# A change to a kernel

A Trainium2 kernel in raw Bass. Each change is traced through the code before it is run; then its result is given, and at the end why.

## The inputs

From the reference program:

~~~python
kernel_name = 'mk_conv_seq_d1_conv_nchw256_136b67'
_drawn_inputs = setup_inputs
def setup_inputs(seed: int = 0):
    np.random.seed(seed)
    _w = jnp.asarray
    def _rec_inputs():
        import jax
        import jax.numpy as jnp
        _gk = jax.random.key(seed)
        x = -0.0002928 + 1 * jax.random.normal(jax.random.fold_in(_gk, 1), (4, 256, 64, 64), jnp.float32)
        return x
    x = _rec_inputs()
    def _L0_conv_setup():
        import jax, jax.numpy as jnp
        import numpy as np
        B, C, H, W = (4, 256, 64, 64)
        CK = C // 8
        key = jax.random.key(seed)
        ks = jax.random.split(key, 9)
        s = 0.02
        return {'x': jax.random.normal(ks[0], (B, C, H, W), dtype=jnp.float32), 'Wq': jax.random.normal(ks[1], (CK, C), dtype=jnp.float32) * s, 'bq': jnp.zeros((CK,), dtype=jnp.float32), 'Wk': jax.random.normal(ks[2], (CK, C), dtype=jnp.float32) * s, 'bk': jnp.zeros((CK,), dtype=jnp.float32), 'Wv': jax.random.normal(ks[3], (C, C), dtype=jnp.float32) * s, 'bv': jnp.zeros((C,), dtype=jnp.float32), 'gamma': jnp.asarray(0.01, dtype=jnp.float32), 'Wf': jax.random.normal(ks[4], (C, 2 * C), dtype=jnp.float32) * s, 'bf': jnp.zeros((C,), dtype=jnp.float32)}
    _L0_conv_all = _L0_conv_setup()
    _L0_conv_in = {k: v for k, v in _L0_conv_all.items() if k in ('Wq', 'bq', 'Wk', 'bk', 'Wv', 'bv', 'gamma', 'Wf', 'bf', )}
    del _L0_conv_all
    return {
        "x": x,
        "L0_conv_Wq": _L0_conv_in["Wq"],
        "L0_conv_bq": _L0_conv_in["bq"],
        "L0_conv_Wk": _L0_conv_in["Wk"],
        "L0_conv_bk": _L0_conv_in["bk"],
        "L0_conv_Wv": _L0_conv_in["Wv"],
        "L0_conv_bv": _L0_conv_in["bv"],
        "L0_conv_gamma": _L0_conv_in["gamma"],
        "L0_conv_Wf": _L0_conv_in["Wf"],
        "L0_conv_bf": _L0_conv_in["bf"],
    }
def setup_inputs(seed=0):
    import zlib
    import numpy as np
    out = dict(_drawn_inputs(seed))
    spreads = {'L0_conv_bq': (0.0, 2.0),
     'L0_conv_bk': (0.0, 2.0),
     'L0_conv_bv': (0.0, 2.0),
     'L0_conv_bf': (0.0, 0.1)}
    factors = {'L0_conv_Wq': 25.934, 'L0_conv_Wk': 25.584, 'L0_conv_Wv': 25.517}
    for name, (base, spread) in spreads.items():
        noise = np.random.default_rng([zlib.crc32(name.encode()), seed]).standard_normal(out[name].shape)
        drawn = base * np.exp(spread * noise) if base else spread * noise
        out[name] = jnp.asarray(drawn.astype(out[name].dtype))
    for name, factor in factors.items():
        out[name] = (out[name] * factor).astype(out[name].dtype)
    return out
~~~

## The kernel

This version passes the check below. Parts that the changes do not touch are left out, as marked.

~~~python
import concourse.bass as bass
from concourse import mybir
from contextlib import ExitStack
F32 = mybir.dt.float32
F32R = mybir.dt.float32r
ALU = mybir.AluOpType
ACT = mybir.ActivationFunctionType
AX_X = mybir.AxisListType.X
P = 128
W = 512
def attention_conv(nc, x, wkqT, wv, wf1T, wf2T, vectors, out):
    IMAGES, C_IN, N = x.shape
    CK = wkqT.shape[1] // 2
    VECTORS = vectors.shape[1]
    KT = C_IN // P
    CHUNKS = N // W
    JT = N // P
    JC = W // P
    I = 256
    BLOCKS = N // I
    IT = I // P
    JQ = 4
    QUADS = JT // JQ
    STEPS = BLOCKS * QUADS
    SLOTS = 12
    AHEAD = 12
    HALVES = 2 * STEPS
    BANKS = 4
    CV = C_IN + 2
    LATE = CHUNKS - 2
    OUTS = 3
    R3 = 3 * CK
    SQ = 32
    GROUPS = P // SQ
    CT = C_IN // SQ
    LANDED = 16 * GROUPS
    SCALE = float(CK) ** -0.5
    assert C_IN == KT * P == 2 * P and R3 == 96 and CHUNKS == 8 and BLOCKS == 16 and QUADS == 8 and OUTS == 3
    BETWEEN = {2: 8, 3: 9, 4: 10, 5: 11}
    MADE = {q: k for k, q in enumerate((0, 1, 8, 2, 9, 3, 10, 4, 11, 5, 6, 7))}
    USES = [len(range(r, BLOCKS, OUTS)) for r in range(OUTS)]
    x_v = x.rearrange("b (k p) n -> b p k n", p=P)
    out_v = out.rearrange("b (c q) n -> b q c n", q=SQ)
    conv_d = nc.dram_tensor("conv_d", (IMAGES, C_IN, N), F32, kind="Internal").ap()
    conv_v = conv_d.rearrange("b (k p) n -> b p k n", p=P)
    conv_q = conv_d.rearrange("b (c q) n -> b q c n", q=SQ)
    with ExitStack() as ctx:
        def sb(name, shape, dt):
            return ctx.enter_context(nc.sbuf_tensor(name, shape, dt))
        def sem(name):
            return ctx.enter_context(nc.semaphore(name))
        keys = sb("keys", [R3, N], F32R)
        queries = sb("queries", [R3, N], F32R)
        val_hi = sb("val_hi", [P, JT, CV], F32R)
        val_lo = sb("val_lo", [P, JT, C_IN], F32R)
        raw = sb("raw", [P, SLOTS, JQ, I], F32)
        hi = sb("hi", [P, 2, JQ * I], F32R)
        lo = sb("lo", [P, 2, JQ * I], F32R)
        xf = sb("xf", [P, 2, KT, W], F32)
# ... lines 60 to 64 left out
        top_m = sb("top_m", [P, OUTS, I], F32)
# ... lines 66 to 79 left out
        kq_rest = sb("kq_rest", [P, W], F32)
        q_raw = sb("q_raw", [P, W], F32)
        bkkqq = sb("bkkqq", [P, 1], F32)
        vec = sb("vec", [P, VECTORS], F32)
        bias = sb("bias", [P, KT], F32)
        bv_c, bf_c, gam = vec[:, 0:KT], vec[:, KT:2 * KT], vec[:, 2 * KT:2 * KT + 1]
# ... lines 86 to 91 left out
        ps_s = ctx.enter_context(nc.psum_tensor("ps_s", [P, BANKS, 2, I], F32))
        ps_p = ctx.enter_context(nc.psum_tensor("ps_p", [P, 2, W], F32))
        ps_o = ctx.enter_context(nc.psum_tensor("ps_o", [P, 2, W], F32))
        wkq_loaded, wvf_loaded, wf2_loaded = sem("wkq_loaded"), sem("wvf_loaded"), sem("wf2_loaded")
        vec_loaded = sem("vec_loaded")
        wkq_hi_done, wf2_hi_done, wvf_hi_done = sem("wkq_hi_done"), sem("wf2_hi_done"), sem("wvf_hi_done")
        wkq_split, wf2_split, wvf_split = sem("wkq_split"), sem("wf2_split"), sem("wvf_split")
        wvf_ready, id_zeroed, id_made, ones_done = sem("wvf_ready"), sem("id_zeroed"), sem("id_made"), sem("ones_done")
        x_loaded = [sem(f"x_loaded{i}") for i in range(2)]
        x_hi_done, x_split = sem("x_hi_done"), sem("x_split")
        kq_ready, bkq_spread = sem("kq_ready"), sem("bkq_spread")
        k_rest_done, q_rest_done, k_copied, q_copied = sem("k_rest_done"), sem("q_rest_done"), sem("k_copied"), sem("q_copied")
        q_raw_done, q_rounded = sem("q_raw_done"), sem("q_rounded")
        kq_seen, wkq_zeroed = sem("kq_seen"), sem("wkq_zeroed")
        k_hi_done, q_hi_done, k_out, q_out = sem("k_hi_done"), sem("q_hi_done"), sem("k_out"), sem("q_out")
        conv_ready, conv_done = sem("conv_ready"), sem("conv_done")
# ... lines 108 to 113 left out
        m_done, sub0_half, sub0_done, hi0_half = sem("m_done"), sem("sub0_half"), sem("sub0_done"), sem("hi0_half")
        sub_done, hi_done, p_done, lo_done, pv_done = (
            sem("sub_done"), sem("hi_done"), sem("p_done"), sem("lo_done"), sem("pv_done"))
# ... lines 117 to 121 left out
        def span(c):
            return slice(c * W, (c + 1) * W)
        def snap(eng, value):
            return value if isinstance(value, int) else eng.snap(value)
        def store_piece(queue, b, n, i, g):
            at = n * I + i * P + g * SQ
            queue.dma_start(out_v[bass.ds(b, 1), :, :, at:at + SQ].rearrange("b q c n -> q (b c) n"),
                            result[g * SQ:(g + 1) * SQ, n % OUTS, :, i * SQ:(i + 1) * SQ]).then_inc(
                                stored[n % OUTS], 16)
        def images(eng, project, attend, finish_last):
            def project_image(b, first):
                for c in range(CHUNKS):
                    project(b, c, first)
            def attend_image(b, last_image):
                attend(b, 0, 0, last_image)
                with eng.Fori(0, 4) as t:
                    for k in range(1, 4):
                        attend(b, t * 3 + k, k % 3, last_image)
                for n in range(13, BLOCKS):
                    attend(b, n, n % 3, last_image)
# ... lines 142 to 149 left out
        def _(sp):
            def load_x(b, c):
                sp.dma_start(xf[:, c % 2], x_v[bass.ds(b, 1), :, :, span(c)].rearrange(
                    "b p k n -> p (b k) n")).then_inc(x_loaded[c % 2], 16)
            def store_conv(b, c):
                for ot in range(KT):
                    sp.wait_ge(conv_done, b * (2 * CHUNKS) + (2 * c + ot + 1))
                    sp.dma_start(conv_v[bass.ds(b, 1), :, ot, span(c)].rearrange("b p n -> p (b n)"),
                                 conv_st[:, ot]).then_inc(conv_stored[ot], 16)
            def load_conv(b, n):
                sp.wait_ge(stored[n % OUTS], b * (LANDED * IT * USES[n % OUTS]) + LANDED * IT * (n // OUTS + 1))
                for i in range(IT):
                    for g in range(GROUPS):
                        at = n * I + i * P + g * SQ
                        sp.dma_start(result[g * SQ:(g + 1) * SQ, n % OUTS, :, i * SQ:(i + 1) * SQ], conv_q[
                            bass.ds(b, 1), :, :, at:at + SQ].rearrange(
                            "b q c n -> q (b c) n")).then_inc(conv_loaded[n % OUTS], 16)
            def store(b, n):
                sp.wait_ge(finished, b * BLOCKS + (n + 1))
                for i in range(IT):
                    for g in range(GROUPS):
                        store_piece(sp, b, n, i, g)
            def store_last(b, n):
                for i in range(IT):
                    sp.wait_ge(half_finished, i + 1)
                    for g in range(GROUPS if i == 0 else GROUPS // 2):
                        store_piece(sp, b, n, i, g)
            def project_image(b, first):
                for c in range(CHUNKS):
                    if c + 2 < CHUNKS and (c > 0 or first):
                        sp.wait_ge(x_split, b * CHUNKS + (c + 1))
                        load_x(b, c + 2)
                    store_conv(b, c)
# ... lines 183 to 200 left out
                        load_conv(b, n + OUTS)
            for i in range(OUTS):
                sp.sem_inc(stored[i], LANDED * IT)
            load_x(0, 0)
            sp.dma_start(vec[:], vectors).then_inc(vec_loaded, 16)
            sp.dma_start(wf2_raw, wf2T.rearrange("(k p) n -> p k n", p=P)).then_inc(wf2_loaded, 16)
            sp.dma_start(wv_raw, wv.rearrange("(k p) n -> p k n", p=P)).then_inc(wvf_loaded, 16)
            sp.dma_start(wf1_raw, wf1T.rearrange("(k p) n -> p k n", p=P)).then_inc(wvf_loaded, 16)
            load_x(0, 1)
            project_image(0, True)
# ... lines 211 to 217 left out
        def _(pe):
# ... lines 219 to 230 left out
            def warm_up():
                pe.wait_ge(id_made, 1)
                for _ in range(12):
                    nc.tensor.matmul(ps_s[:, 0, 0, 0:P], ident[:], ident[:], start=True, stop=True)
            def product3(dst, a_hi, a_lo, b_hi, b_lo, halfway=None, hi_first=False):
                terms = [(a, b, k) for k in range(KT) for a, b in ((a_hi, b_hi), (a_hi, b_lo), (a_lo, b_hi))]
                if hi_first:
                    terms = ([(a, b_hi, k) for k in range(KT) for a in (a_hi, a_lo)]
                             + [(a_hi, b_lo, k) for k in range(KT)])
                for i, (a, b, k) in enumerate(terms):
                    if i == (KT * 2 if hi_first else len(terms) // 2) and halfway:
                        halfway()
                    last = nc.tensor.matmul(dst, a(k), b(k), start=(i == 0), stop=(i == len(terms) - 1))
                return last
            def x_hi(c):
                return hi[:, c % 2].rearrange("p (k n) -> p k n", k=KT)
            def x_lo(c):
                return lo[:, c % 2].rearrange("p (k n) -> p k n", k=KT)
            def scores(base, made, jq, n):
                for half in range(2):
                    h = 2 * made + half
                    if h >= BANKS:
                        pe.wait_ge(max_done, base + (h - BANKS + 1))
                    for jl in range(2):
                        j = jq * JQ + 2 * half + jl
                        last = nc.tensor.matmul(ps_s[:, h % BANKS, jl], keys[:, j * P:(j + 1) * P],
                                                queries[:, bass.ds(n * I, I)], start=True, stop=True)
                    last.then_inc(s_ready, 1)
            def project(b, c, first):
                C = snap(pe, b * CHUNKS + c)
                start = first and c == 0
                finishing = not first and c == 0
                last_chunk = c == CHUNKS - 1
                def project_kq(c, C):
                    pe.wait_ge(x_hi_done, C + 1)
                    for k in range(KT):
                        nc.tensor.matmul(ps_p[:, 0], wkq_both[:, k].rearrange("p u r c -> p (u r c)"), x_hi(c)[:, k, :],
                                         start=(k == 0), stop=False)
                    pe.wait_ge(x_split, C + 1)
                    for k in range(KT):
                        last = nc.tensor.matmul(ps_p[:, 0], wkq_high[:, k].rearrange("p u r c -> p (u r c)"),
                                                x_lo(c)[:, k, :], start=False, stop=(k == KT - 1))
                    last.then_inc(kq_ready, 1)
                def convolve(dst, ot, halfway=None):
                    product3(dst, lambda k: wf2_hi[:, k, ot * P:(ot + 1) * P],
                             lambda k: wf2_lo[:, k, ot * P:(ot + 1) * P],
                             lambda k: x_hi(c)[:, k, :], lambda k: x_lo(c)[:, k, :], halfway).then_inc(conv_ready, 1)
                def project_values(j):
                    if j % 2 == 0:
                        pe.wait_ge(v_free, C * 2 + (j // 2 + 1))
                    last = product3(ps_o[:, j // 2, (j % 2) * C_IN:(j % 2 + 1) * C_IN],
                                    lambda k: x_hi(c)[:, k, j * P:(j + 1) * P], lambda k: x_lo(c)[:, k, j * P:(j + 1) * P],
                                    lambda k: wvf_hi[:, k], lambda k: wvf_lo[:, k])
                    if j % 2:
                        last.then_inc(v_ready, 1)
                def early_scores(q):
                    scores(b * HALVES, MADE[q], q % QUADS, q // QUADS)
                if last_chunk:
                    pe.wait_ge(k_out, C + 1)
                    pe.wait_ge(k_copied, C + 1)
                    early_scores(c)
                    for j in range(JC):
                        project_values(j)
                    pe.wait_ge(q_raw_done, b * (CHUNKS - LATE) + (CHUNKS - LATE))
                    convolve(ps_p[:, 0], 0)
                    pe.wait_ge(conv_done, C * 2)
# ... lines 297 to 341 left out
            def attend(b, n, r, last_image):
                B = snap(pe, b * BLOCKS + n)
                Q = snap(pe, B * QUADS)
                H = snap(pe, Q * 2)
# ... lines 346 to 360 left out
                def values(t, i, v, p, width, opens, closes, tiles=range(JQ)):
                    for jl in tiles:
                        j = t * JQ + jl
                        last = nc.tensor.matmul(ps_o[:, i, 0:width], p[:, t % 2, jl * I + i * P:jl * I + (i + 1) * P],
                                                v[:, j, 0:width], start=opens and jl == 0, stop=closes and jl == JQ - 1,
                                                skip_group_check=True)
                    return last
                def lead(t, i):
                    if t == 0:
                        pe.wait_ge(o_scaled, B * IT + (i + 1 - IT))
                    values(t, i, val_hi, hi, CV, t == 0, False)
                    values(t, i, val_lo, hi, C_IN, False, False)
                def trail(t, i):
                    last = values(t, i, val_hi, lo, CV, False, t == QUADS - 1)
                    if i == IT - 1:
                        last.then_inc(pv_done, 1)
                    elif t == QUADS - 1:
                        last.then_inc(o_half_ready, 1)
                def lead_first():
                    pe.wait_ge(hi0_half, b + 1)
                    for two in (range(0, 2), range(2, JQ)):
                        if two[0]:
                            pe.wait_ge(hi_done, Q + 1)
                        for i in range(IT):
                            if two[0] == 0:
                                pe.wait_ge(v_free, b * (2 * CHUNKS) + (2 * CHUNKS + 1 + i))
                            values(0, i, val_hi, hi, CV, True, False, two)
                            values(0, i, val_lo, hi, C_IN, False, False, two)
                for t in range(QUADS):
                    if first and t == 2:
                        pe.wait_ge(q_out, b * CHUNKS + CHUNKS)
                        pe.wait_ge(q_copied, b * CHUNKS + CHUNKS)
                    if first and t == 0:
                        scores_ahead(t)
# ... lines 395 to 421 left out
        def _(act):
# ... lines 423 to 425 left out
            act.wait_ge(wkq_loaded, 16)
            nc.scalar.activation(wkq_high[:, :, :, 0], wkq_pair, ACT.Copy).then_inc(wkq_hi_done, 1)
            nc.scalar.activation(wkq_both[:, :, :, 0], wkq_pair, ACT.Copy).then_inc(wkq_hi_done, 1)
            def split_x(b, c):
                act.wait_ge(x_loaded[c % 2], b * (8 * CHUNKS) + 16 * (c // 2 + 1))
                nc.scalar.activation(hi[:, c % 2], xf[:, c % 2].rearrange("p k n -> p (k n)"),
                                     ACT.Copy).then_inc(x_hi_done, 1)
            def keep_scores(base, made, slot, folded=False):
                for half in range(2):
                    act.wait_ge(max_done if folded else s_ready, base + (2 * made + half + 1))
                    nc.scalar.activation(raw[:, slot, 2 * half:2 * half + 2], ps_s[:, (2 * made + half) % BANKS],
                                         ACT.Copy).then_inc(raw_done, 1)
            def project(b, c, first):
                C = snap(act, b * CHUNKS + c)
# ... lines 440 to 442 left out
                def kq_hi(c, C):
                    act.wait_ge(kq_ready, C + 1)
                    nc.scalar.activation(keys[0:CK, span(c)], ps_p[0:CK, 0], ACT.Identity,
                                         bias=bkkqq[0:CK]).then_inc(k_hi_done, 1)
                    if c < LATE:
                        nc.scalar.activation(queries[2 * CK:R3, span(c)], ps_p[2 * CK:R3, 0], ACT.Identity,
                                             bias=bkkqq[2 * CK:R3]).then_inc(q_hi_done, 1)
                    else:
                        act.wait_ge(q_out, C)
                        nc.scalar.activation(q_raw[2 * CK:P], ps_p[2 * CK:P, 0], ACT.Identity,
                                             bias=bkkqq[2 * CK:P]).then_inc(q_raw_done, 1)
                def conv_out(src, ot, C=C):
                    act.wait_ge(conv_ready, C * 2 + (ot + 1))
                    if not start:
                        act.wait_ge(conv_stored[ot], C * 16)
                    nc.scalar.activation(conv_st[:, ot], src, ACT.Identity, bias=bias[:, ot:ot + 1]).then_inc(conv_done, 1)
                def values_out(h):
                    act.wait_ge(v_ready, C * 2 + (h + 1))
                    nc.scalar.activation(val_hi[:, c * JC + 2 * h:c * JC + 2 * h + 2, 0:C_IN],
                                         ps_o[:, h].rearrange("p (j c) -> p j c", j=2), ACT.Copy).then_inc(v_hi_done, 1)
                def early_scores(q):
                    keep_scores(b * HALVES, MADE[q], q, last_chunk)
                if last_chunk:
# ... lines 466 to 472 left out
                    nc.scalar.activation(hi[:, 0, 0:2 * I], raw[:, 0, 0:2].rearrange("p j i -> p (j i)"), ACT.Exp,
                                         scale=SCALE).then_inc(hi0_half, 1)
                    act.wait_ge(sub0_done, b + 1)
                    nc.scalar.activation(hi[:, 0, 2 * I:4 * I], raw[:, 0, 2:4].rearrange("p j i -> p (j i)"), ACT.Exp,
                                         scale=SCALE).then_inc(hi_done, 1)
                    act.wait_ge(conv_done, C * 2 + 2)
                    exponential(b * STEPS, 0, 0)
                    return
                if start:
                    split_x(0, 0)
                    act.wait_ge(wf2_loaded, 16)
                    nc.scalar.activation(wf2_hi[:], wf2_raw, ACT.Copy).then_inc(wf2_hi_done, 1)
                    act.wait_ge(vec_loaded, 16)
                    act.wait_ge(bkq_spread, 1)
                kq_hi(c, C)
                if start:
                    act.wait_ge(wvf_ready, 1)
                    nc.scalar.activation(wvf_hi[:], ps_o[:, :, 0:C_IN], ACT.Copy, scale=gam).then_inc(wvf_hi_done, 1)
                    act.wait_ge(wvf_split, 1)
                if finishing:
                    act.wait_ge(pv_done, b * STEPS)
                elif not start:
# ... lines 495 to 501 left out
                if c == CHUNKS - 2:
                    kq_hi(c + 1, C + 1)
                    early_scores(c)
                else:
                    conv_out(ps_p[:, 1], 1)
                    early_scores(c)
            def exponential_hi(t, slot):
                nc.scalar.activation(hi[:, t % 2], raw[:, slot].rearrange("p j i -> p (j i)"), ACT.Exp,
                                     scale=SCALE).then_inc(hi_done, 1)
            def exponential(Q, t, slot):
                if not (isinstance(Q, int) and Q + t == 0):
                    act.wait_ge(lo_done, Q + t)
                nc.scalar.activation(ps_p[:].rearrange("p h n -> p (h n)"), raw[:, slot].rearrange("p j i -> p (j i)"),
                                     ACT.Exp, scale=SCALE).then_inc(p_done, 1)
            def attend(b, n, r, last_image):
                B = snap(act, b * BLOCKS + n)
                Q = snap(act, B * QUADS)
                H = snap(act, Q * 2)
# ... lines 520 to 534 left out
            def finish_last(b):
                act.wait_ge(half_finished, IT)
                for g in range(GROUPS // 2, GROUPS):
                    store_piece(act, b - 1, BLOCKS - 1, IT - 1, g)
            images(act, project, attend, finish_last)
        @block.vector
        def _(dve):
# ... lines 542 to 546 left out
            def spread_bkq():
                dve.wait_ge(vec_loaded, 16)
                nc.vector.memset(bkkqq[R3:P], 0.0)
                nc.vector.tensor_copy(bkkqq[0:CK], bkq[0:CK])
                last = nc.vector.tensor_copy(bkkqq[2 * CK:R3], bkq[CK:2 * CK])
                last.then_inc(bkq_spread, 1)
            def setup_wf2():
                dve.wait_ge(wf2_hi_done, 1)
                nc.vector.tensor_tensor(wf2_lo[:], wf2_raw, wf2_hi[:].bitcast(F32), ALU.subtract).then_inc(wf2_split, 1)
            def setup_values():
                dve.wait_ge(wvf_hi_done, 1)
                nc.vector.scalar_tensor_tensor(wvf_lo[:], ps_o[:, :, 0:C_IN], gam, wvf_hi[:].bitcast(F32),
                                               ALU.mult, ALU.subtract)
                nc.vector.scalar_tensor_tensor(bias[:], ps_s[:, 0, 0:KT, 0], gam, bf_c, ALU.mult, ALU.add).then_inc(wvf_split, 1)
            dve.sem_inc(v_free, 2)
            def split_x(C, c):
                dve.wait_ge(x_hi_done, C + 1)
                nc.vector.tensor_tensor(lo[:, c % 2], xf[:, c % 2].rearrange("p k n -> p (k n)"), hi[:, c % 2].bitcast(F32),
                                        ALU.subtract).then_inc(x_split, 1)
            def fold_scores(base, made, old, new, halves=(0, 1), at_once=False):
                for half in halves:
                    h = 2 * made + half
                    scores = ps_s[:, (2 * made + half) % BANKS]
                    dve.wait_ge(s_ready if at_once else raw_done, base + (h + 1))
                    if half == 0 and old is None:
                        nc.vector.tensor_copy(top[:, new], scores).then_inc(max_done, 1)
                    else:
                        dve.wait_ge(max_done, base + h)
                        nc.vector.tensor_tensor(top[:, new], scores, top[:, new if half else old],
                                                ALU.max).then_inc(max_done, 1)
            def reduce_top(folded):
                dve.wait_ge(max_done, folded)
                nc.vector.tensor_tensor(top_j[:], top[:, 0, 0], top[:, 0, 1], ALU.max).then_inc(top_j_done, 1)
            def turn_top(B):
                dve.wait_ge(top_j_done, B + 1)
                nc.vector.transpose(top_turned[:], top_j[:]).then_inc(top_t_done, 1)
            def reduce_turned(B):
                dve.wait_ge(top_t_done, B + 1)
                nc.vector.tensor_reduce(top_group[:].unsqueeze(2), top_turned[:].rearrange("p (u k) -> p u k", k=32), AX_X,
                                        ALU.max).then_inc(top_group_done, 1)
            def top_across(B):
                dve.wait_ge(top_group_done, B + 1)
                nc.vector.tensor_copy(top_over[:], top_group[P // 2:P]).then_inc(half_over, 1)
                dve.wait_ge(half_over, B + 1)
                nc.vector.tensor_tensor(top_half[:], top_group[0:P // 2], top_over[:], ALU.max).then_inc(half_done, 1)
                dve.wait_ge(half_done, B + 1)
                nc.vector.tensor_copy(top_over[0:32], top_half[32:64]).then_inc(quarter_over, 1)
                dve.wait_ge(quarter_over, B + 1)
                nc.vector.tensor_tensor(top_all[0:32], top_half[0:32], top_over[0:32], ALU.max).then_inc(quarter_done, 1)
                dve.wait_ge(quarter_done, B + 1)
                nc.vector.tensor_copy(top_all[32:64], top_all[0:32]).then_inc(half_filled, 1)
                dve.wait_ge(half_filled, B + 1)
                nc.vector.tensor_copy(top_all[64:P], top_all[0:64]).then_inc(top_all_done, 1)
            def spread_top(B, r):
                dve.wait_ge(top_all_done, B + 1)
                nc.vector.transpose(top_m[:, r], top_all[:].unsqueeze(2).broadcast_to((P, I // 32, 32))).then_inc(m_done, 1)
            def subtract_first(B):
                dve.wait_ge(m_done, B + 1)
                for half, done in enumerate((sub0_half, sub0_done)):
                    two = raw[:, 0, 2 * half:2 * half + 2]
                    nc.vector.tensor_tensor(two, two, top_m[:, 0].unsqueeze(1).broadcast_to((P, 2, I)),
                                            ALU.subtract).then_inc(done, 1)
            def split_p(Q, t):
                dve.wait_ge(p_done, Q + (t + 1))
                nc.vector.tensor_tensor(lo[:, t % 2], ps_p[:].rearrange("p h n -> p (h n)"), hi[:, t % 2].bitcast(F32),
                                        ALU.subtract).then_inc(lo_done, 1)
            def normalise(B, i, first=False):
                if i == 0:
                    dve.wait_ge(o_half_ready, B + 1)
                else:
                    dve.wait_ge(pv_done, B * QUADS + QUADS)
                nc.vector.reciprocal(inv[:, i:i + 1], ps_o[:, i, C_IN:C_IN + 1]).then_inc(inv_done, 1)
                dve.wait_ge(inv_done, B * IT + (i + 1))
                if i == 0 and not first:
                    dve.wait_ge(o_turned, B)
                nc.vector.tensor_scalar(o_norm[:, i], ps_o[:, i, 0:C_IN], inv[:, i:i + 1], None,
                                        ALU.mult).then_inc(o_scaled, 1)
            def turn_out(B):
                dve.wait_ge(o_scaled, (B + 1) * IT)
                nc.vector.transpose(o_turn[:], o_norm[:].rearrange("p i (c q) -> p c i q", q=SQ)).then_inc(o_turned, 1)
            def finish_image(b):
                normalise(b * BLOCKS - 1, 1)
                turn_out(b * BLOCKS - 1)
            def finish_tile(i):
                dve.wait_ge(o_scaled, IMAGES * BLOCKS * IT - IT + i + 1)
                nc.vector.transpose(o_turn[:, :, i], o_norm[:, i].rearrange("p (c q) -> p c q", q=SQ)).then_inc(half_turned, 1)
                dve.wait_ge(half_turned, i + 1)
                last = result[:, (BLOCKS - 1) % OUTS, :, i * SQ:(i + 1) * SQ]
                if i == 0:
                    dve.wait_ge(conv_loaded[0], IMAGES * (LANDED * IT * USES[0]))
                nc.vector.tensor_tensor(last, o_turn[:, :, i], last, ALU.add).then_inc(half_finished, 1)
            def finish_last(b):
                normalise(b * BLOCKS - 1, 1)
                finish_tile(1)
            def project(b, c, first):
                C = snap(dve, b * CHUNKS + c)
                start = first and c == 0
                finishing = not first and c == 0
                last_chunk = c == CHUNKS - 1
                def kq_lo(c, C):
                    dve.wait_ge(k_hi_done, C + 1)
                    nc.vector.scalar_tensor_tensor(kq_rest[CK:2 * CK], ps_p[0:CK, 0], bkkqq[0:CK],
                                                   keys[0:CK, span(c)].bitcast(F32), ALU.add,
                                                   ALU.subtract).then_inc(k_rest_done, 1)
                    dve.wait_ge(k_rest_done, C + 1)
                    nc.vector.tensor_tensor(keys[2 * CK:R3, span(c)], ps_p[CK:2 * CK, 0], kq_rest[CK:2 * CK],
                                            ALU.add).then_inc(k_out, 1)
                    if c >= LATE:
                        return
                    if c == 0 and not first:
                        dve.wait_ge(q_out, C)
                    dve.wait_ge(q_hi_done, b * LATE + (c + 1))
                    nc.vector.scalar_tensor_tensor(kq_rest[R3:P], ps_p[2 * CK:R3, 0], bkkqq[2 * CK:R3],
                                                   queries[2 * CK:R3, span(c)].bitcast(F32), ALU.add,
                                                   ALU.subtract).then_inc(q_rest_done, 1)
                    dve.wait_ge(q_rest_done, C + 1)
                    nc.vector.tensor_tensor(queries[CK:2 * CK, span(c)], ps_p[R3:P, 0], kq_rest[R3:P],
                                            ALU.add).then_inc(q_out, 1)
                def values_lo(h):
                    dve.wait_ge(v_hi_done, C * 2 + (h + 1))
                    j2 = slice(c * JC + 2 * h, c * JC + 2 * h + 2)
                    nc.vector.tensor_tensor(val_lo[:, j2, :], ps_o[:, h].rearrange("p (j c) -> p j c", j=2),
                                            val_hi[:, j2, 0:C_IN].bitcast(F32), ALU.subtract).then_inc(v_free, 1)
                def early_scores(q):
                    fold_scores(b * HALVES, MADE[q], None if q % QUADS == 0 else q // QUADS, q // QUADS,
                                at_once=last_chunk)
                if last_chunk:
# ... lines 674 to 676 left out
                    reduce_turned(b * BLOCKS)
                    top_across(b * BLOCKS)
                    spread_top(b * BLOCKS, 0)
                    subtract_first(b * BLOCKS)
                    values_lo(0)
                    values_lo(1)
                    split_p(b * STEPS, 0)
                    return
                if start:
                    spread_bkq()
                    split_x(0, 0)
                    setup_wf2()
                if finishing:
                    finish_image(b)
                kq_lo(c, C)
                if c == CHUNKS - 2:
                    split_x(C + 1, c + 1)
                if start:
                    setup_values()
                values_lo(0)
                values_lo(1)
                if c in BETWEEN:
# ... lines 699 to 702 left out
            def attend(b, n, r, last_image):
                B = snap(dve, b * BLOCKS + n)
                Q = snap(dve, B * QUADS)
                H = snap(dve, Q * 2)
# ... lines 707 to 739 left out
        def _(pool):
# ... lines 741 to 744 left out
            def subtract_top(r, slot):
                nc.gpsimd.tensor_tensor(raw[:, slot], raw[:, slot], top_m[:, r].unsqueeze(1).broadcast_to((P, JQ, I)),
                                        ALU.subtract).then_inc(sub_done, 1)
            def add_conv(B, r, loaded):
                pool.wait_ge(o_turned, B + 1)
                pool.wait_ge(conv_loaded[r], loaded)
                nc.gpsimd.tensor_tensor(result[:, r], o_turn[:].rearrange("p c i q -> p c (i q)"), result[:, r],
                                        ALU.add).then_inc(finished, 1)
            def finish_image(b):
                add_conv(b * BLOCKS - 1, 0, b * (LANDED * IT * USES[0]))
                pool.wait_ge(finished, b * BLOCKS)
            def project(b, c, first):
                if c == 0 and not first:
                    finish_image(b)
                C = snap(pool, b * CHUNKS + c)
                if c == CHUNKS - 1:
                    pool.wait_ge(q_out, C)
                elif c > 0:
                    pool.wait_ge(x_split, C + 1)
                pool.wait_ge(k_hi_done, C + 1)
                pool.sem_inc(kq_seen, 1)
                nc.gpsimd.tensor_copy(keys[CK:2 * CK, span(c)], keys[0:CK, span(c)]).then_inc(k_copied, 1)
                if c < LATE:
                    pool.wait_ge(q_hi_done, b * LATE + (c + 1))
                    pool.wait_ge(k_copied, C + 1)
                    pool.sem_inc(kq_seen, 1)
                    nc.gpsimd.tensor_copy(queries[0:CK, span(c)], queries[2 * CK:R3, span(c)]).then_inc(q_copied, 1)
                    pool.wait_ge(q_copied, C + 1)
                    pool.wait_ge(x_hi_done, C + 2)
                    nc.gpsimd.tensor_tensor(lo[:, (c + 1) % 2], xf[:, (c + 1) % 2].rearrange("p k n -> p (k n)"),
                                            hi[:, (c + 1) % 2].bitcast(F32), ALU.subtract).then_inc(x_split, 1)
                else:
                    L = snap(pool, b * (CHUNKS - LATE) + (c - LATE))
                    pool.wait_ge(k_copied, C + 1)
                    pool.wait_ge(q_raw_done, L + 1)
                    pool.sem_inc(kq_seen, 1)
                    nc.gpsimd.tensor_copy(queries[2 * CK:R3, span(c)], q_raw[2 * CK:R3]).then_inc(q_rounded, 1)
                    pool.wait_ge(q_rounded, L + 1)
                    pool.sem_inc(kq_seen, 1)
                    nc.gpsimd.tensor_copy(queries[0:CK, span(c)], queries[2 * CK:R3, span(c)]).then_inc(q_copied, 1)
                    pool.wait_ge(q_copied, C + 1)
                    pool.wait_ge(q_out, C)
                    nc.gpsimd.tensor_tensor(kq_rest[R3:P], q_raw[2 * CK:R3], queries[2 * CK:R3, span(c)].bitcast(F32),
                                            ALU.subtract).then_inc(q_rest_done, 1)
                    pool.wait_ge(q_rest_done, C + 1)
                    nc.gpsimd.tensor_tensor(queries[CK:2 * CK, span(c)], q_raw[R3:P], kq_rest[R3:P],
                                            ALU.add).then_inc(q_out, 1)
                if c == CHUNKS - 1:
                    pool.wait_ge(q_out, C + 1)
                    pool.wait_ge(sub0_done, b + 1)
                    pool.sem_inc(sub_done, 1)
                    subtract_top(0, 1)
            def attend(b, n, r, last_image):
                B = snap(pool, b * BLOCKS + n)
                last_block = isinstance(n, int) and n == BLOCKS - 1
                for t in range(QUADS):
# ... lines 801 to 804 left out
                        add_conv(B - 1, before, b * (LANDED * IT * USES[before]) + (use * (LANDED * IT) + LANDED * IT))
                    if t == QUADS - 3 and isinstance(n, int) and n == 0:
                        pool.wait_ge(raw_done, b * HALVES + 2 * AHEAD)
                    if t < QUADS - 2:
                        subtract_top(r, slot)
                    elif not last_block:
                        if t == QUADS - 2:
# ... lines 812 to 814 left out
def kernel(**inputs):
# ... lines 816 to 835 left out
    args = [nc.dram_tensor(name, a.shape, mybir.dt.from_np(a.dtype), kind="ExternalInput").ap()
            for name, a in arrays.items()]
    out = nc.dram_tensor("out", (images, c, h * w), F32, kind="ExternalOutput").ap()
# ... lines 839 to 842 left out
~~~

## The check

Each version is built for the chip and then run in the instruction-level simulator with its race detector on. The run must end, and the outputs must be finite and agree with the reference within bounds. A version can fail by a data race, a semaphore race, a deadlock, NaN or inf, wrong values, a read of memory that it has not written, or a refusal by the build. The simulator fills memory that was never written with NaN and refuses most reads of bytes that still belong to an earlier tile.

## Change 1, to the kernel above

~~~diff
--- before.py
+++ after.py
@@ -96,7 +96,10 @@
         vec_loaded = sem("vec_loaded")
         wkq_hi_done, wf2_hi_done, wvf_hi_done = sem("wkq_hi_done"), sem("wf2_hi_done"), sem("wvf_hi_done")
         wkq_split, wf2_split, wvf_split = sem("wkq_split"), sem("wf2_split"), sem("wvf_split")
+        bias_done = sem("bias_done")
         wvf_ready, id_zeroed, id_made, ones_done = sem("wvf_ready"), sem("id_zeroed"), sem("id_made"), sem("ones_done")
+        x0_loaded = [sem(f"x0_loaded{k}") for k in range(KT)]
+        x0_hi_half, x0_split = sem("x0_hi_half"), sem("x0_split")
         x_loaded = [sem(f"x_loaded{i}") for i in range(2)]
         x_hi_done, x_split = sem("x_hi_done"), sem("x_split")
         kq_ready, bkq_spread = sem("kq_ready"), sem("bkq_spread")
@@ -201,7 +204,9 @@
                         load_conv(b, n + OUTS)
             for i in range(OUTS):
                 sp.sem_inc(stored[i], LANDED * IT)
-            load_x(0, 0)
+            for k in range(KT):
+                sp.dma_start(xf[:, 0, k], x_v[0:1, :, k, 0:W].rearrange("b p n -> p (b n)")).then_inc(x0_loaded[k], 16)
+            sp.sem_inc(x_loaded[0], 16)
             sp.dma_start(vec[:], vectors).then_inc(vec_loaded, 16)
             sp.dma_start(wf2_raw, wf2T.rearrange("(k p) n -> p k n", p=P)).then_inc(wf2_loaded, 16)
             sp.dma_start(wv_raw, wv.rearrange("(k p) n -> p k n", p=P)).then_inc(wvf_loaded, 16)
@@ -262,12 +267,18 @@
                 finishing = not first and c == 0
                 last_chunk = c == CHUNKS - 1
                 def project_kq(c, C):
-                    pe.wait_ge(x_hi_done, C + 1)
                     for k in range(KT):
+                        if first and c == 0 and k == 0:
+                            pe.wait_ge(x0_hi_half, 1)
+                        else:
+                            pe.wait_ge(x_hi_done, C + 1)
                         nc.tensor.matmul(ps_p[:, 0], wkq_both[:, k].rearrange("p u r c -> p (u r c)"), x_hi(c)[:, k, :],
                                          start=(k == 0), stop=False)
-                    pe.wait_ge(x_split, C + 1)
                     for k in range(KT):
+                        if first and c == 0 and k == 0:
+                            pe.wait_ge(x0_split, 1)
+                        else:
+                            pe.wait_ge(x_split, C + 1)
                         last = nc.tensor.matmul(ps_p[:, 0], wkq_high[:, k].rearrange("p u r c -> p (u r c)"),
                                                 x_lo(c)[:, k, :], start=False, stop=(k == KT - 1))
                     last.then_inc(kq_ready, 1)
@@ -387,7 +398,7 @@
                             values(0, i, val_hi, hi, CV, True, False, two)
                             values(0, i, val_lo, hi, C_IN, False, False, two)
                 for t in range(QUADS):
-                    if first and t == 2:
+                    if first and t == QUADS - 1:
                         pe.wait_ge(q_out, b * CHUNKS + CHUNKS)
                         pe.wait_ge(q_copied, b * CHUNKS + CHUNKS)
                     if first and t == 0:
@@ -426,6 +437,11 @@
             act.wait_ge(wkq_loaded, 16)
             nc.scalar.activation(wkq_high[:, :, :, 0], wkq_pair, ACT.Copy).then_inc(wkq_hi_done, 1)
             nc.scalar.activation(wkq_both[:, :, :, 0], wkq_pair, ACT.Copy).then_inc(wkq_hi_done, 1)
+            def split_first():
+                for k in range(KT):
+                    act.wait_ge(x0_loaded[k], 16)
+                    nc.scalar.activation(hi[:, 0, k * W:(k + 1) * W], xf[:, 0, k], ACT.Copy).then_inc(
+                        x0_hi_half if k == 0 else x_hi_done, 1)
             def split_x(b, c):
                 act.wait_ge(x_loaded[c % 2], b * (8 * CHUNKS) + 16 * (c // 2 + 1))
                 nc.scalar.activation(hi[:, c % 2], xf[:, c % 2].rearrange("p k n -> p (k n)"),
@@ -444,13 +460,19 @@
                     act.wait_ge(kq_ready, C + 1)
                     nc.scalar.activation(keys[0:CK, span(c)], ps_p[0:CK, 0], ACT.Identity,
                                          bias=bkkqq[0:CK]).then_inc(k_hi_done, 1)
+                    if c == CHUNKS - 1:
+                        nc.scalar.activation(keys[CK:2 * CK, span(c)], ps_p[0:CK, 0], ACT.Identity,
+                                             bias=bkkqq[0:CK]).then_inc(k_copied, 1)
+                        return
                     if c < LATE:
                         nc.scalar.activation(queries[2 * CK:R3, span(c)], ps_p[2 * CK:R3, 0], ACT.Identity,
                                              bias=bkkqq[2 * CK:R3]).then_inc(q_hi_done, 1)
                     else:
-                        act.wait_ge(q_out, C)
-                        nc.scalar.activation(q_raw[2 * CK:P], ps_p[2 * CK:P, 0], ACT.Identity,
-                                             bias=bkkqq[2 * CK:P]).then_inc(q_raw_done, 1)
+                        q_keep(c, C)
+                def q_keep(c, C):
+                    act.wait_ge(q_out, C)
+                    nc.scalar.activation(q_raw[2 * CK:P], ps_p[2 * CK:P, 0], ACT.Identity,
+                                         bias=bkkqq[2 * CK:P]).then_inc(q_raw_done, 1)
                 def conv_out(src, ot, C=C):
                     act.wait_ge(conv_ready, C * 2 + (ot + 1))
                     if not start:
@@ -479,7 +501,7 @@
                     exponential(b * STEPS, 0, 0)
                     return
                 if start:
-                    split_x(0, 0)
+                    split_first()
                     act.wait_ge(wf2_loaded, 16)
                     nc.scalar.activation(wf2_hi[:], wf2_raw, ACT.Copy).then_inc(wf2_hi_done, 1)
                     act.wait_ge(vec_loaded, 16)
@@ -488,7 +510,7 @@
                 if start:
                     act.wait_ge(wvf_ready, 1)
                     nc.scalar.activation(wvf_hi[:], ps_o[:, :, 0:C_IN], ACT.Copy, scale=gam).then_inc(wvf_hi_done, 1)
-                    act.wait_ge(wvf_split, 1)
+                    act.wait_ge(bias_done, 1)
                 if finishing:
                     act.wait_ge(pv_done, b * STEPS)
                 elif not start:
@@ -502,6 +524,7 @@
                 if c == CHUNKS - 2:
                     kq_hi(c + 1, C + 1)
                     early_scores(c)
+                    q_keep(c + 1, C + 1)
                 else:
                     conv_out(ps_p[:, 1], 1)
                     early_scores(c)
@@ -556,13 +579,19 @@
             def setup_values():
                 dve.wait_ge(wvf_hi_done, 1)
                 nc.vector.scalar_tensor_tensor(wvf_lo[:], ps_o[:, :, 0:C_IN], gam, wvf_hi[:].bitcast(F32),
-                                               ALU.mult, ALU.subtract)
-                nc.vector.scalar_tensor_tensor(bias[:], ps_s[:, 0, 0:KT, 0], gam, bf_c, ALU.mult, ALU.add).then_inc(wvf_split, 1)
+                                               ALU.mult, ALU.subtract).then_inc(wvf_split, 1)
+                nc.vector.scalar_tensor_tensor(bias[:], ps_s[:, 0, 0:KT, 0], gam, bf_c, ALU.mult,
+                                               ALU.add).then_inc(bias_done, 1)
             dve.sem_inc(v_free, 2)
             def split_x(C, c):
                 dve.wait_ge(x_hi_done, C + 1)
                 nc.vector.tensor_tensor(lo[:, c % 2], xf[:, c % 2].rearrange("p k n -> p (k n)"), hi[:, c % 2].bitcast(F32),
                                         ALU.subtract).then_inc(x_split, 1)
+            def split_first():
+                for k in range(KT):
+                    dve.wait_ge(x0_hi_half if k == 0 else x_hi_done, 1)
+                    nc.vector.tensor_tensor(lo[:, 0, k * W:(k + 1) * W], xf[:, 0, k], hi[:, 0, k * W:(k + 1) * W].bitcast(F32),
+                                            ALU.subtract).then_inc(x0_split if k == 0 else x_split, 1)
             def fold_scores(base, made, old, new, halves=(0, 1), at_once=False):
                 for half in halves:
                     h = 2 * made + half
@@ -600,12 +629,11 @@
             def spread_top(B, r):
                 dve.wait_ge(top_all_done, B + 1)
                 nc.vector.transpose(top_m[:, r], top_all[:].unsqueeze(2).broadcast_to((P, I // 32, 32))).then_inc(m_done, 1)
-            def subtract_first(B):
+            def subtract_first(B, half):
                 dve.wait_ge(m_done, B + 1)
-                for half, done in enumerate((sub0_half, sub0_done)):
-                    two = raw[:, 0, 2 * half:2 * half + 2]
-                    nc.vector.tensor_tensor(two, two, top_m[:, 0].unsqueeze(1).broadcast_to((P, 2, I)),
-                                            ALU.subtract).then_inc(done, 1)
+                two = raw[:, 0, 2 * half:2 * half + 2]
+                nc.vector.tensor_tensor(two, two, top_m[:, 0].unsqueeze(1).broadcast_to((P, 2, I)),
+                                        ALU.subtract).then_inc(sub0_done if half else sub0_half, 1)
             def split_p(Q, t):
                 dve.wait_ge(p_done, Q + (t + 1))
                 nc.vector.tensor_tensor(lo[:, t % 2], ps_p[:].rearrange("p h n -> p (h n)"), hi[:, t % 2].bitcast(F32),
@@ -644,6 +672,9 @@
                 finishing = not first and c == 0
                 last_chunk = c == CHUNKS - 1
                 def kq_lo(c, C):
+                    k_lo(c, C)
+                    q_lo(c, C)
+                def k_lo(c, C):
                     dve.wait_ge(k_hi_done, C + 1)
                     nc.vector.scalar_tensor_tensor(kq_rest[CK:2 * CK], ps_p[0:CK, 0], bkkqq[0:CK],
                                                    keys[0:CK, span(c)].bitcast(F32), ALU.add,
@@ -651,6 +682,7 @@
                     dve.wait_ge(k_rest_done, C + 1)
                     nc.vector.tensor_tensor(keys[2 * CK:R3, span(c)], ps_p[CK:2 * CK, 0], kq_rest[CK:2 * CK],
                                             ALU.add).then_inc(k_out, 1)
+                def q_lo(c, C):
                     if c >= LATE:
                         return
                     if c == 0 and not first:
@@ -677,22 +709,24 @@
                     reduce_turned(b * BLOCKS)
                     top_across(b * BLOCKS)
                     spread_top(b * BLOCKS, 0)
-                    subtract_first(b * BLOCKS)
+                    subtract_first(b * BLOCKS, 0)
                     values_lo(0)
                     values_lo(1)
+                    subtract_first(b * BLOCKS, 1)
                     split_p(b * STEPS, 0)
                     return
                 if start:
                     spread_bkq()
-                    split_x(0, 0)
+                    split_first()
                     setup_wf2()
                 if finishing:
                     finish_image(b)
-                kq_lo(c, C)
+                k_lo(c, C)
+                if start:
+                    setup_values()
+                q_lo(c, C)
                 if c == CHUNKS - 2:
                     split_x(C + 1, c + 1)
-                if start:
-                    setup_values()
                 values_lo(0)
                 values_lo(1)
                 if c in BETWEEN:
@@ -753,6 +787,22 @@
             def finish_image(b):
                 add_conv(b * BLOCKS - 1, 0, b * (LANDED * IT * USES[0]))
                 pool.wait_ge(finished, b * BLOCKS)
+            def late_queries(b, c):
+                C = snap(pool, b * CHUNKS + c)
+                L = snap(pool, b * (CHUNKS - LATE) + (c - LATE))
+                pool.wait_ge(q_raw_done, L + 1)
+                pool.sem_inc(kq_seen, 1)
+                nc.gpsimd.tensor_copy(queries[2 * CK:R3, span(c)], q_raw[2 * CK:R3]).then_inc(q_rounded, 1)
+                pool.wait_ge(q_rounded, L + 1)
+                pool.sem_inc(kq_seen, 1)
+                nc.gpsimd.tensor_copy(queries[0:CK, span(c)], queries[2 * CK:R3, span(c)]).then_inc(q_copied, 1)
+                pool.wait_ge(q_copied, C + 1)
+                pool.wait_ge(q_out, C)
+                nc.gpsimd.tensor_tensor(kq_rest[R3:P], q_raw[2 * CK:R3], queries[2 * CK:R3, span(c)].bitcast(F32),
+                                        ALU.subtract).then_inc(q_rest_done, 1)
+                pool.wait_ge(q_rest_done, C + 1)
+                nc.gpsimd.tensor_tensor(queries[CK:2 * CK, span(c)], q_raw[R3:P], kq_rest[R3:P],
+                                        ALU.add).then_inc(q_out, 1)
             def project(b, c, first):
                 if c == 0 and not first:
                     finish_image(b)
@@ -761,9 +811,10 @@
                     pool.wait_ge(q_out, C)
                 elif c > 0:
                     pool.wait_ge(x_split, C + 1)
-                pool.wait_ge(k_hi_done, C + 1)
-                pool.sem_inc(kq_seen, 1)
-                nc.gpsimd.tensor_copy(keys[CK:2 * CK, span(c)], keys[0:CK, span(c)]).then_inc(k_copied, 1)
+                if c < CHUNKS - 1:
+                    pool.wait_ge(k_hi_done, C + 1)
+                    pool.sem_inc(kq_seen, 1)
+                    nc.gpsimd.tensor_copy(keys[CK:2 * CK, span(c)], keys[0:CK, span(c)]).then_inc(k_copied, 1)
                 if c < LATE:
                     pool.wait_ge(q_hi_done, b * LATE + (c + 1))
                     pool.wait_ge(k_copied, C + 1)
@@ -773,24 +824,10 @@
                     pool.wait_ge(x_hi_done, C + 2)
                     nc.gpsimd.tensor_tensor(lo[:, (c + 1) % 2], xf[:, (c + 1) % 2].rearrange("p k n -> p (k n)"),
                                             hi[:, (c + 1) % 2].bitcast(F32), ALU.subtract).then_inc(x_split, 1)
-                else:
-                    L = snap(pool, b * (CHUNKS - LATE) + (c - LATE))
+                elif c < CHUNKS - 1:
                     pool.wait_ge(k_copied, C + 1)
-                    pool.wait_ge(q_raw_done, L + 1)
-                    pool.sem_inc(kq_seen, 1)
-                    nc.gpsimd.tensor_copy(queries[2 * CK:R3, span(c)], q_raw[2 * CK:R3]).then_inc(q_rounded, 1)
-                    pool.wait_ge(q_rounded, L + 1)
-                    pool.sem_inc(kq_seen, 1)
-                    nc.gpsimd.tensor_copy(queries[0:CK, span(c)], queries[2 * CK:R3, span(c)]).then_inc(q_copied, 1)
-                    pool.wait_ge(q_copied, C + 1)
-                    pool.wait_ge(q_out, C)
-                    nc.gpsimd.tensor_tensor(kq_rest[R3:P], q_raw[2 * CK:R3], queries[2 * CK:R3, span(c)].bitcast(F32),
-                                            ALU.subtract).then_inc(q_rest_done, 1)
-                    pool.wait_ge(q_rest_done, C + 1)
-                    nc.gpsimd.tensor_tensor(queries[CK:2 * CK, span(c)], q_raw[R3:P], kq_rest[R3:P],
-                                            ALU.add).then_inc(q_out, 1)
+                    late_queries(b, c)
                 if c == CHUNKS - 1:
-                    pool.wait_ge(q_out, C + 1)
                     pool.wait_ge(sub0_done, b + 1)
                     pool.sem_inc(sub_done, 1)
                     subtract_top(0, 1)
@@ -805,6 +842,10 @@
                         add_conv(B - 1, before, b * (LANDED * IT * USES[before]) + (use * (LANDED * IT) + LANDED * IT))
                     if t == QUADS - 3 and isinstance(n, int) and n == 0:
                         pool.wait_ge(raw_done, b * HALVES + 2 * AHEAD)
+                    if t == 3 and isinstance(n, int) and n == 0:
+                        pool.wait_ge(sub_done, B * QUADS + (t + 2))
+                        late_queries(b, CHUNKS - 1)
+                        pool.wait_ge(q_out, b * CHUNKS + CHUNKS)
                     if t < QUADS - 2:
                         subtract_top(r, slot)
                     elif not last_block:
~~~

### Trace

1. The hunks in order.
- New semaphores `bias_done`, `x0_loaded[0..1]`, `x0_hi_half`, `x0_split`.
- SP: the first load of `xf[:, 0]` becomes two DMAs, plus `sem_inc(x_loaded[0], 16)`.
- PE: `project_kq` waits per half for chunk 0 of the first image.
- PE: the wait on `q_out`/`q_copied` moves from t=2 to t=7.
- ACT: `split_first`; for chunk 7 a second activation writes `keys[CK:2 * CK]` and increments `k_copied`; `q_keep` moves behind `early_scores(6)`; the wait on `wvf_split` becomes `bias_done`.
- DVE: `wvf_split` moves to the first operation of `setup_values`; `split_first`; `subtract_first` is cut in halves around `values_lo`; `kq_lo` is cut, with `setup_values` in between.
- Pool: `late_queries`; the chunk-7 key copy goes; chunk 7's queries move to t=3 of block 0.

2. Do the first loads cover the tile? k=0 and k=1 each write 512 columns of `xf[:, 0, k]`, each with its own semaphore, waited to the full 16. The Trainium skill's DMA page says only the full 16 means landed, and that in-flight DMAs should not share a semaphore; that is kept here. Chunk 2 waits for `x_loaded[0]` at 0 + 16*(1+1) = 32, which is 16 by hand plus 16 from its own DMA. No wait at 16 remains in the printed code.

3. Can `load_x(0, 2)` overwrite `xf[:, 0]` early? SP waits for `x_split` 1. That increment is on DVE's k=1 subtraction, behind k=0 in the same FIFO, and each half follows ACT's read through `x0_hi_half` or `x_hi_done`. Both are closed.

4. Does PE read a missing half? High half 0 waits for `x0_hi_half`, high half 1 for `x_hi_done` 1, low half 0 for `x0_split`, low half 1 for `x_split` 1. The ranges `k * W:(k + 1) * W` match `x_hi(c)[:, k]`. `x_hi_done` and `x_split` still rise by one for chunk 0, so the later counts hold.

5. Is `bias` or PSUM exposed by the earlier `wvf_split`? `wvf_lo` has been written and `ps_o` read when it fires. The bias operation still reads `ps_s[:, 0, 0:KT, 0]`. ACT's convolution outputs wait for `bias_done`. PE's first scores go to bank h=0 without a `max_done` wait, so the read must be ordered otherwise. Those scores read `queries[CK:2 * CK]`, whose `q_out` 1 comes from `q_lo`, now behind `setup_values` on DVE. Their exact wait is left out in `project`, but what they read of those rows has only that producer. The move of `q_lo` therefore preserves the order.

6. Does the move make a cycle? `setup_values` needs `wvf_hi_done`, which ACT gives after `kq_hi(0)` and `wvf_ready`. ACT's `kq_hi(0)` needs no `q_out`. `fold_weights` is left out; no printed line makes its result depend on `q_out`.

7. Is ACT's replacement copy equal? Pool copied the rounded `keys[0:CK]`. ACT applies the same Identity with the same bias to the same `ps_p[0:CK, 0]` and the same F32R output, so rows 32..63 equal rows 0..31. Starts 0 and 32 are quadrant starts, and ACT may read PSUM and write SBUF.

8. Could DVE's chunk-7 `k_lo` collide with it? `k_hi_done` 8 fires on the first activation; the second still reads bank `ps_p[:, 0]`, quadrant 0, and `k_lo` reads the same quadrant. The Trainium skill's PSUM page counts reads against reads as collisions. ACT runs `kq_hi(7)` and then `early_scores(6)`, whose h=20 copy increments `raw_done` to 21. DVE's fold for chunk 6 waits for `raw_done` 21, as `at_once` is false. If `k_lo(7)` follows that fold, the second activation has finished. The DVE call site for chunk 7 is left out, so this remains the tightest place; the printed helper alone has no wait on `k_copied`.

9. Can `k_copied` be met by the wrong increment? Pool makes 1..7 and ACT makes 8. PE waits for 8, which needs all. Pool's wait for 7 in chunk 6 could be helped by ACT only if `project_kq(7)` ran ahead of Pool's chunk-6 copy. PE's waits before it are left out. The printed chunk-7 form pairs `k_out` and `k_copied` before scores, but no printed line places the chunk-6 pair. This is a residual risk, not a shown fault.

10. Is `q_keep(7)` late for its bank? PE's `convolve(ps_p[:, 0], 0)` waits for `q_raw_done` at b*2 + 2, so the queries are out first. ACT waits for `q_out` 7, given by Pool's `late_queries` for chunk 6, which needs only `q_raw_done` 1 and `q_out` 6. There is no loop. `q_keep` reads quadrants 2 and 3 while `k_lo` reads 0 and 1.

11. Does Pool at t=3 count correctly? Project leaves `sub_done` at 2 in block 0: one `sem_inc` and one subtraction. t=0, 1, 2 bring 5, and the wait is 0 + 3 + 2 = 5. `late_queries(b, 7)` then needs `q_raw_done` 2, gives `q_rounded` 2, `q_copied` 8, `q_rest_done` 8 and `q_out` 8. For image 1 the bases are 8, 2 and 64, giving `q_out` 16 and `sub_done` 69. Each Pool read of a Pool result has a wait between.

12. Does any score read chunk 7's queries before then? Twelve quads are ahead. Block 0 at t makes step t+12: t=0..3 is block 1, t=4..7 block 2, columns 512..767. Chunk 7 is columns 3584..4095, blocks 14 and 15. PE's wait at t=7 still comes long before. Chunk 6 serves blocks 12 and 13. Does PE at t=7 block Pool? Pool's t=3 work needs only ACT results already made, so no.

13. Does the split `subtract_first` deadlock? DVE now waits for `v_hi_done` of chunk 7 before `sub0_done`. ACT waits for `sub0_done` only after the first half exponential, and no values output is printed after that point, so those outputs lie earlier. Pool's `sub0_done` wait and ACT's second half still get their data. The removed Pool wait on `q_out` 8 guarded no operand of `subtract_top(0, 1)`, which reads `raw` and `top_m`; `top_m` was written before `sub0_half`.

14. Is `q_raw` or `kq_rest` reused before t=3 is over? The next writer of either query part is the next image. DVE waits for `q_out` C at its chunk 0, and ACT's next `q_keep` waits for a later `q_out`. Both are closed.

15. Forecast: no printed line establishes a fault. The riskiest new access is ACT's second read of `ps_p[0:CK, 0]` beside DVE's `k_lo(7)`, closed by the fold's wait on `raw_done` if the left-out call stands behind it; a bank conflict is the next likeliest result.

Verdict before the run: it passes the check (chance of passing: 62 in 100).

### Result

The version failed with a semaphore race.

~~~text
SemaphoreRace: Activation (I-6817) increments semaphore 127:k_copied from 7 to 8 and is not ordered after Pool (I-11061)'s wait for it >= 7, which can be met by Pool (I-11058) (incremented it to 7) and also by this update: on hardware the wait may pass after either.
~~~

## Trying a fix

Step 9 names this residual risk. Activation's update is the new chunk-7 copy's `k_copied` 8; Pool's increment to 7 and wait for 7 are chunk 6's. Activation must be ordered after that increment. A wait before both chunk-7 activations supplies this and keeps them adjacent.

~~~diff
--- before.py
+++ after.py
@@ -459,4 +459,6 @@
                 def kq_hi(c, C):
                     act.wait_ge(kq_ready, C + 1)
+                    if c == CHUNKS - 1:
+                        act.wait_ge(k_copied, C)
                     nc.scalar.activation(keys[0:CK, span(c)], ps_p[0:CK, 0], ACT.Identity,
                                          bias=bkkqq[0:CK]).then_inc(k_hi_done, 1)
~~~

For chunk 7, `C` is b*8 + 7, so Activation's increment to b*8 + 8 follows Pool's to b*8 + 7, and no wait for 7 can count it instead. Pool's chunk-6 copy needs `x_split` and `k_hi_done` at b*8 + 7, both given before `kq_hi(7)`, so no cycle appears. The remaining risk is a second fault hidden behind this one, likely around the moved query work or the left-out call sites. Chance of passing: 80 in 100.

The patched version failed with a data race.

~~~text
PsumBankConflict: PSUM bank conflict (core 0): DVE READ(ps_p) and the earlier Activation READ(ps_p) both use PSUM bank 4, partitions 0-31, and nothing orders them: the earlier instruction is Activation instruction #78 and engine DVE is only synchronized with Activation instructions through #77. Two engines may not access one 2048-byte PSUM bank within the same 32-partition quadrant at the same time, reads included and whether or not their bytes overlap (here partitions 0-31 on Activation and 0-31 on DVE): the bank is one single-ported RAM per partition and the hardware does not arbitrate. On trn2 the NEFF runs to completion and NRT reports TRAINIUM_NC_ERROR_TYPE_PSUM_COLLISION (NRT_EXEC_COMPLETED_WITH_ERR, code 1004), a colliding read can return corrupted data and a colliding Activation or DVE write is mostly dropped; measured for every pairing of a PE write, an Activation read or write and a DVE read or write in one block, clean across quadrants and across banks. Order the two with a semaphore wait, or put them on different banks. (neuron-cc's scheduler fences such pairs, in a pass 
~~~

### A second try, on top of the first

The first try's fault is gone, and one that it hid now shows. The message says that DVE reads `ps_p`, bank 4, partitions 0-31, ordered only through Activation #77, while #78 reads the same place. Change 1 made the chunk-7 key copy Activation's second read of `ps_p[0:CK, 0]`. The first read increments `k_hi_done` to b*8 + 8, and `k_lo(7)` waits for just that before reading `ps_p[0:CK, 0]`; the second read increments only `k_copied`. The first read is thus very likely #77 and the second #78. The fold's wait on `raw_done`, on which step 8 relied, evidently does not stand between them. A repair can make `k_lo(7)` wait for the second read. `k_copied` at C + 1 reports it already; the left-out call site need not be touched. The trace cuts the message short inside its last parenthesis.

~~~diff
--- before.py
+++ after.py
@@ -679,4 +679,6 @@
                 def k_lo(c, C):
                     dve.wait_ge(k_hi_done, C + 1)
+                    if c == CHUNKS - 1:
+                        dve.wait_ge(k_copied, C + 1)
                     nc.vector.scalar_tensor_tensor(kq_rest[CK:2 * CK], ps_p[0:CK, 0], bkkqq[0:CK],
                                                    keys[0:CK, span(c)].bitcast(F32), ALU.add,
~~~

The count b*8 + 8 is reached only by Activation's second copy, so both of its reads of quadrant 0 end before DVE's. That copy waits for Pool's chunk-6 copy, which depends on nothing that DVE does at or after `k_lo(7)`, so no cycle forms. `q_keep(7)` reads quadrants 2 and 3 and stays clear of `k_lo(7)`. A third fault may still hide in later work, such as Pool's moved queries or the split subtraction. Chance of passing: 83 in 100.

The patched version passed the check.

The run confirms both waits together in the simulator; the patched version was not run on a chip. The two faults are cured, and change 1's early key copy stays. DVE's `k_lo(7)` gives up its overlap with the second activation. The first wait also holds back `k_hi_done` 8, though the `k_copied` count needs only the second activation behind it. The first try's forecast named two likely places, "the moved query work or the left-out call sites". The hidden fault was the collision of step 8, which turns on the left-out call site of `k_lo(7)`.

## Why change 1 failed

By the first message and the order of a counted semaphore, an increment that a wait does not count but by which it can also be met must be ordered after that wait, or after the increments that it counts. Before the change Pool made all eight `k_copied` increments of an image in program order, so the eighth could not come ahead of the wait for 7.

The second message gives the other rule: two engines may not access one PSUM bank in one quadrant at once, reads included. Before the change, ACT read `ps_p[0:CK, 0]` once per chunk, and `k_hi_done` covered that read.

On a chip, harm from the semaphore race is unclear and not run: an early pass would let Pool start `late_queries` before its key copy lands, but that code reads no keys, and PE's wait for 8 needs all eight increments. Other waiters are not printed. The bank conflict is different: its message names a hardware error and possibly corrupted reads.

The trace in hindsight. Step 9 stood at the failing pair and asked too little. It held that the wait for 7 could be helped "only if `project_kq(7)` ran ahead of Pool's chunk-6 copy", and called this "a residual risk, not a shown fault". That was the order to rule out, and no printed line does so.

The printed chain shows the gap: `kq_hi(7)` follows `kq_ready` 8, and `project_kq(7)` follows `x_hi_done` 8 and `x_split` 8, whose eighth increments come from ACT and DVE. Pool's own increments of `x_split` all come in chunks 0 to 5, before its seventh `k_copied` increment and its wait for 7. `kq_seen` is incremented by Pool, but no printed line waits on it. The patched version adds the missing link with ACT's wait on `k_copied`.

Step 8 named the bank conflict with `k_lo(7)` and noted that the helper has no wait on `k_copied`. It then let a left-out call site behind the fold close the case. The second run shows that nothing orders the two reads. The patched version puts the order into the helper.

Step 11 has a wrong number that does not touch either fault. For image 1, `B` is 16 and `B * QUADS` is 128, not 64, so Pool's wait on `sub_done` is for 133, not 69.

To carry over. When a change moves one increment of a counted semaphore to another engine, list every wait on lower values, and find for each a chain to the moved increment from the passed wait or from the increments that it counts. A final wait that needs all increments does not supply that chain. When a change adds a second PSUM read behind the one that carries the signal, order every other engine's access to that bank and quadrant before or after the second read too; the signal of the first read does not cover it.
